# A change to a kernel

A Trainium2 kernel in raw Bass. Each change is traced through the code before it is run; then its result is given, and at the end why.

## The inputs

From the reference program:

~~~python
kernel_name = 'mk_cond_seq_d2_seqx_r4_045e4b'
~~~

The reference program's inputs, by name, type and shape:

~~~text
x: float32 [32, 256, 256]
cond_256: float32 [32, 64]
L0_cond_norm_w: float32 [256, 64]
L0_cond_up_w: float32 [2048, 256]
L0_cond_down_w: float32 [256, 1024]
L1_cond_Wd: float32 [128, 256]
L1_cond_bd: float32 [128]
L1_cond_Wu: float32 [256, 128]
L1_cond_bu: float32 [256]
L1_cond_Wdd: float32 [32768, 64]
L1_cond_bdd: float32 [32768]
L1_cond_Wdu: float32 [32768, 64]
L1_cond_bdu: float32 [32768]
~~~

## The kernel

This version passes the check below.

~~~python
from contextlib import ExitStack
import concourse.bass as bass
from concourse import mybir
F32 = mybir.dt.float32
F16 = mybir.dt.float16
BF16 = mybir.dt.bfloat16
I32 = mybir.dt.int32
ALU = mybir.AluOpType
ACT = mybir.ActivationFunctionType
AX = mybir.AxisListType
P = 128
B, S, D = 32, 256, 256
C = 64
FF = 1024
BN = 128
TPB = S // P
NT = B * TPB
KD = D // P
JF = FF // P
NC = FF // 512
DELTA_SCALE = 0.1
RMS_EPS = 1e-6
QUANT_EPS = 1e-5
QMAX = 127.0
ROUND = 1.5 * 2.0 ** 23
RSQRT_GUESS = float(0x5F3759DF)
GCH = 16
BCH = 8
CHUNK = GCH * P
NGC = P // GCH
NBK = P // BCH
NGEN = 2 * NGC
GENERATED = 2 * NGEN
U_SCALE = 256.0
W_SCALE = 256.0
C_SCALE = 16.0
A_SCALE = 256.0
XT_SLOTS = 2
XN_SLOTS = 4
QT_SLOTS = 3
AM_SLOTS = 8
X1_SLOTS = 20
X1N_SLOTS = 4
X1T_SLOTS = 3
AD_SLOTS = 3
OUT_SLOTS = 2
N_SMALL = 6
N_NEWTON = 11
DOWN = 3
END = NT + 9
def adapter_step(b):
    if b >= B - 4:
        return (NT + 1, NT + 2, NT + 3, NT + 5)[b - B + 4]
    return max(2 * b + 10, NGEN + 4 + (3 * b + 1) // 2)
ADAPT = [adapter_step(b) for b in range(B)]
def sequences(s, lead):
    return [b for b in range(B) if ADAPT[b] - lead == s]
def split_tiles(s):
    return [2 * b + i for b in range(B) for i in range(TPB) if ADAPT[b] - 4 + i == s]
def pool_cols(q):
    return 768 if q < 2 else 1152
def after(engine, semaphore, count):
    if count > 0:
        engine.wait_ge(semaphore, count)
def build(nc, xT, xn, condT, norm_wT, up_wT, down_wT, WdT, bd, WuT, bu, WddT, bddT, WduT, bduT, out):
    with ExitStack() as ctx:
        def sb(name, shape, dt):
            return ctx.enter_context(nc.sbuf_tensor(name, shape, dt))
        def sem(name):
            return ctx.enter_context(nc.semaphore(name))
        ones = sb("ones", [P, P], F32)
        zero = sb("zero", [P, 1], F32)
        threehalf = sb("threehalf", [P, TPB], F32)
        warm = sb("warm", [P, 1], F32)
        cond2 = sb("cond2", [P, B], F32)
        cdiag_hi = sb("cdiag_hi", [P, 2, B], F16)
        cdiag_lo = sb("cdiag_lo", [P, 2, B], F16)
        normw = sb("normw", [C, D], F32)
        scaleT = sb("scaleT", [P, KD, B], F32)
        stage = sb("stage", [P, 2, CHUNK], F32)
        wsplit = sb("wsplit", [P, 2, 2, CHUNK], F16)
        up_hi = sb("up_hi", [P, NC, KD, 2, 512], F16)
        up_lo = sb("up_lo", [P, NC, KD, 2, 512], F16)
        tern = sb("tern", [P, JF, D], BF16)
        wsum = sb("wsum", [P, 4], F32)
        base = sb("base", [P, 2, 256], F32)
        bias_raw = sb("bias_raw", [P, 2, 256], F32)
        adapt = sb("adapt", [P, 2, B, 256], F32)
        raw_up = adapt[:, 1].rearrange("p b m -> p (b m)")[:, 0:NC * 2048].rearrange(
            "p (c k n) -> p c k n", c=NC, k=KD)
        bd_col = sb("bd_col", [P, 1], F32)
        bu_row = sb("bu_row", [1, D], F32)
        bu_hi = sb("bu_hi", [1, D], F16)
        bu_lo = sb("bu_lo", [1, D], F16)
        scale_row = sb("scale_row", [1, P], F16)
        xT_s = sb("xT_s", [P, XT_SLOTS, KD, S], F32)
        xn_s = sb("xn_s", [P, XN_SLOTS, TPB, D], F32)
        xs_hi = sb("xs_hi", [P, 2, KD, S], F16)
        xs_lo = sb("xs_lo", [P, 2, KD, S], F16)
        sq_junk = sb("sq_junk", [P, TPB, D], BF16)
        ssum = sb("ssum", [P, XN_SLOTS, TPB], F32)
        nwt = sb("nwt", [P, 4, TPB], F32)
        rms = sb("rms", [P, XN_SLOTS, TPB], F32)
        amax = sb("amax", [P, AM_SLOTS, 4], F32)
        gel = sb("gel", [P, NC, 512], F32)
        hid = sb("hid", [P, 2, FF], F32)
        qn = sb("qn", [P, 2, FF], BF16)
        qT = sb("qT", [P, QT_SLOTS, JF, P], BF16)
        x1 = sb("x1", [P, X1_SLOTS, D], F32)
        raw_down = x1[:, 0:JF].rearrange("p s d -> p (s d)")
        x1n = sb("x1n", [P, X1N_SLOTS, 2, D], F16)
        x1T = sb("x1T", [P, X1T_SLOTS, 2 * KD, TPB, P], F16)
        ad_hi = sb("ad_hi", [P, AD_SLOTS, 2, 256], F16)
        ad_lo = sb("ad_lo", [P, AD_SLOTS, 2, 256], F16)
        mid = sb("mid", [P, S], F32)
        mid_hi = sb("mid_hi", [P, S], F16)
        mid_lo = sb("mid_lo", [P, S], F16)
        out_s = sb("out_s", [P, OUT_SLOTS, TPB, D], F32)
        bank = [ctx.enter_context(nc.psum_tensor(f"bank{i}", [P, 512], F32)) for i in range(8)]
        u_val = [bank[0], bank[2]]
        u_gate = [bank[1], bank[3]]
        y_ps = bank[4]
        mid_ps = bank[7]
        gen_ps = [bank[5], bank[6], bank[7]]
        out_ps = [bank[5], bank[6]]
        sum_ps = y_ps[:, 0:1]
        ld_cond = sem("ld_cond")
        ld_small = sem("ld_small")
        ld_stage = [sem(f"ld_stage{i}") for i in range(2)]
        ld_up = [sem(f"ld_up{i}") for i in range(NC * KD)]
        ld_down = sem("ld_down")
        ld_xT = [sem(f"ld_xT{i}") for i in range(XT_SLOTS)]
        ld_xn = [sem(f"ld_xn{i}") for i in range(XN_SLOTS)]
        const_ready = sem("const_ready")
        cdiag_ready = sem("cdiag_ready")
        scale_full = sem("scale_full")
        scale_ready = sem("scale_ready")
        up_hi_ready = sem("up_hi_ready")
        up_ready = sem("up_ready")
        absum_ready = sem("absum_ready")
        absum_full = sem("absum_full")
        tern_ready = sem("tern_ready")
        base_ready = sem("base_ready")
        w_scaled = sem("w_scaled")
        w_hi_p = sem("w_hi_p")
        w_hi_v = sem("w_hi_v")
        w_lo_v = sem("w_lo_v")
        w_lo_p = sem("w_lo_p")
        gen_full = sem("gen_full")
        gen_done = sem("gen_done")
        xs_hi_done = sem("xs_hi_done")
        xs_done = sem("xs_done")
        sq_done = sem("sq_done")
        ms_done = sem("ms_done")
        guess_done = sem("guess_done")
        newton = sem("newton")
        rms_done = sem("rms_done")
        u_full = sem("u_full")
        gelu_done = sem("gelu_done")
        hid_done = sem("hid_done")
        amax_done = sem("amax_done")
        amax127_done = sem("amax127_done")
        qscale_done = sem("qscale_done")
        deq_done = sem("deq_done")
        q_done = sem("q_done")
        qn_done = sem("qn_done")
        turn = sem("turn")
        qT_done = [sem(f"qT_done{i}") for i in range(QT_SLOTS)]
        y_full = sem("y_full")
        x1_done = sem("x1_done")
        x1_hi_done = sem("x1_hi_done")
        x1_lo_done = sem("x1_lo_done")
        x1T_done = [sem(f"x1T_done{i}") for i in range(X1N_SLOTS)]
        ad_hi_done = sem("ad_hi_done")
        ad_done = sem("ad_done")
        mid_full = sem("mid_full")
        relu_done = sem("relu_done")
        mid_done = sem("mid_done")
        o_full = sem("o_full")
        bu_ready = sem("bu_ready")
        out_done = sem("out_done")
        stored = [sem(f"stored{i}") for i in range(OUT_SLOTS)]
        def up_part(part, c, k):
            return part[:, c, k].rearrange("p v f -> p (v f)")
        def slot_count(n, slots):
            return 16 * (n // slots + 1)
        def ad_views(b, w):
            src = adapt[:, w, b, :].rearrange("p (x h m) -> p h x m", h=2, x=NBK)
            hi, lo = (part[:, b % AD_SLOTS, w].rearrange("p (h x m) -> p h x m", h=2, x=NBK) for part in (ad_hi, ad_lo))
            return src, hi, lo
        block = ctx.enter_context(nc.Block())
        @block.sync
        def _(sp):
            def load_x(b):
                after(sp, xs_done, b - XT_SLOTS + 1)
                sp.dma_start(xT_s[:, b % XT_SLOTS], xT[b]).then_inc(ld_xT[b % XT_SLOTS], 16)
                after(sp, x1_done, (b - XN_SLOTS + 1) * TPB)
                sp.dma_start(xn_s[:, b % XN_SLOTS], xn[b]).then_inc(ld_xn[b % XN_SLOTS], 16)
            def load_chunk(q):
                after(sp, w_lo_v, q - 1)
                after(sp, w_lo_p, q - 1)
                src, at = (WddT, q) if q < NGC else (WduT, q - NGC)
                sp.dma_start(stage[:, q % 2, :], src[:, at * CHUNK:(at + 1) * CHUNK]).then_inc(ld_stage[q % 2], 16)
            def transpose_q(t):
                sp.wait_ge(qn_done, t + 1)
                after(sp, y_full, t - QT_SLOTS + 1)
                sp.sem_inc(turn)
                sp.dma_start(qT[:, t % QT_SLOTS], qn[:, t % 2], transpose=True).then_inc(qT_done[t % QT_SLOTS], 16)
            def transpose_x1(t):
                sp.wait_ge(x1_lo_done, t + 1)
                after(sp, mid_full, t // TPB - X1T_SLOTS + 1)
                sp.sem_inc(turn)
                sp.dma_start(x1T[:, t // TPB % X1T_SLOTS, :, t % TPB], x1n[:, t % X1N_SLOTS].rearrange("p h d -> p (h d)"),
                             transpose=True).then_inc(x1T_done[t % X1N_SLOTS], 16)
            def store(b):
                sp.wait_ge(out_done, b + 1)
                sp.dma_start(out[b], out_s[:, b % OUT_SLOTS]).then_inc(stored[b % OUT_SLOTS], 16)
            for half in range(2):
                sp.dma_start(cond2[half * C:(half + 1) * C, :], condT).then_inc(ld_cond, 16)
            sp.dma_start(normw[:], norm_wT).then_inc(ld_cond, 16)
            for n in range(NC * KD):
                sp.dma_start(raw_up[:, n // KD, n % KD], up_wT[:, n // KD, n % KD]).then_inc(ld_up[n], 16)
                if n == 0:
                    load_x(0)
            load_chunk(0)
            for i, (w, b) in enumerate(((WdT, bddT), (WuT, bduT))):
                sp.dma_start(base[:, i, :], w).then_inc(ld_small, 16)
                sp.dma_start(bias_raw[:, i, :], b).then_inc(ld_small, 16)
            sp.dma_start(bd_col[:], bd).then_inc(ld_small, 16)
            sp.dma_start(bu_row[:], bu).then_inc(ld_small, 16)
            load_x(1)
            sp.dma_start(raw_down, down_wT).then_inc(ld_down, 16)
            load_chunk(1)
            for s in range(END):
                for t in split_tiles(s - 1):
                    transpose_x1(t)
                if 0 <= s - 1 < NT:
                    transpose_q(s - 1)
                for b in sequences(s, -2):
                    store(b)
                if s % TPB == 0 and s // TPB + 2 < B:
                    load_x(s // TPB + 2)
                if 2 <= s + 2 < NGEN:
                    load_chunk(s + 2)
            sp.wait_ge(turn, 2 * NT)
            for i in range(OUT_SLOTS):
                sp.wait_ge(stored[i], 16 * (B // OUT_SLOTS))
        @block.gpsimd
        def _(pool):
            nc.gpsimd.memset(threehalf[:], 1.5).then_inc(const_ready, 1)
            nc.gpsimd.memset(zero[:], 0.0).then_inc(const_ready, 1)
            nc.gpsimd.memset(cdiag_hi[:], 0.0).then_inc(const_ready, 1)
            nc.gpsimd.memset(cdiag_lo[:], 0.0).then_inc(const_ready, 1)
            nc.gpsimd.memset(ones[:], 1.0).then_inc(const_ready, 1)
            nc.gpsimd.memset(scale_row[:], A_SCALE).then_inc(const_ready, 1)
            def low_part(q):
                cols = slice(CHUNK - pool_cols(q), CHUNK)
                pool.wait_ge(w_hi_p, q + 1)
                nc.gpsimd.tensor_tensor(wsplit[:, q % 2, 1, cols], stage[:, q % 2, cols], wsplit[:, q % 2, 0, cols],
                                        ALU.subtract).then_inc(w_lo_p, 1)
            def rsqrt(b):
                nh, y, tmp = nwt[:, 1], nwt[:, 2], nwt[:, 3]
                pool.wait_ge(guess_done, b * 2 + 2)
                for n in range(3):
                    at = b * N_NEWTON + 4 * n
                    if n:
                        pool.wait_ge(newton, at)
                    nc.gpsimd.tensor_tensor(tmp, y, y, ALU.mult).then_inc(newton, 1)
                    pool.wait_ge(newton, at + 1)
                    nc.gpsimd.tensor_tensor(tmp, tmp, nh, ALU.mult).then_inc(newton, 1)
                    pool.wait_ge(newton, at + 2)
                    nc.gpsimd.tensor_tensor(tmp, tmp, threehalf[:], ALU.add).then_inc(newton, 1)
                    pool.wait_ge(newton, at + 3)
                    if n < 2:
                        nc.gpsimd.tensor_tensor(y, y, tmp, ALU.mult).then_inc(newton, 1)
                    else:
                        after(pool, hid_done, (b - XN_SLOTS + 1) * TPB * NC)
                        nc.gpsimd.tensor_tensor(rms[:, b % XN_SLOTS], y, tmp, ALU.mult).then_inc(rms_done, 1)
            def adapter_low(b):
                pool.wait_ge(ad_hi_done, b * 2 + 2)
                for w in range(2):
                    src, hi, lo = ad_views(b, w)
                    ins = nc.gpsimd.tensor_tensor(lo, src, hi, ALU.subtract)
                ins.then_inc(ad_done, 1)
            def middle_low(b):
                pool.wait_ge(relu_done, b * 2 + 2)
                nc.gpsimd.tensor_tensor(mid_lo[:], mid[:], mid_hi[:], ALU.subtract).then_inc(mid_done, 1)
            rsqrt(0)
            pool.wait_ge(ld_small, 16 * N_SMALL)
            nc.gpsimd.tensor_copy(bu_hi[:], bu_row[:]).then_inc(bu_ready, 1)
            pool.wait_ge(bu_ready, 1)
            nc.gpsimd.tensor_tensor(bu_lo[:], bu_row[:], bu_hi[:], ALU.subtract).then_inc(bu_ready, 1)
            for s in range(END):
                for b in sequences(s, -1):
                    middle_low(b)
                if s % TPB == 1 and s // TPB + 1 < B:
                    rsqrt(s // TPB + 1)
                for b in sequences(s, 2):
                    adapter_low(b)
                if s < NGEN:
                    low_part(s)
        @block.scalar
        def _(act):
            def high_part(q):
                act.wait_ge(ld_stage[q % 2], slot_count(q, 2))
                after(act, gen_full, 2 * q - 2)
                first, rest = slice(CHUNK - pool_cols(q), CHUNK), slice(0, CHUNK - pool_cols(q))
                nc.scalar.activation(stage[:, q % 2, first], stage[:, q % 2, first], ACT.Copy, scale=W_SCALE
                                     ).then_inc(w_scaled, 1)
                nc.scalar.activation(wsplit[:, q % 2, 0, rest], stage[:, q % 2, rest], ACT.Copy, scale=W_SCALE
                                     ).then_inc(w_hi_v, 1)
                act.wait_ge(w_scaled, q + 1)
                nc.scalar.copy(wsplit[:, q % 2, 0, first], stage[:, q % 2, first]).then_inc(w_hi_p, 1)
            def scaled_high(b):
                act.wait_ge(scale_ready, 1)
                act.wait_ge(ld_xT[b % XT_SLOTS], slot_count(b, XT_SLOTS))
                after(act, u_full, (b - 1) * TPB * NC)
                for k in range(KD):
                    nc.scalar.activation(xs_hi[:, b % 2, k], xT_s[:, b % XT_SLOTS, k], ACT.Copy,
                                         scale=scaleT[:, k, b:b + 1]).then_inc(xs_hi_done, 1)
            def squares(b):
                after(act, sq_done, b * TPB)
                act.wait_ge(ld_xn[b % XN_SLOTS], slot_count(b, XN_SLOTS))
                after(act, ms_done, b - XN_SLOTS + 1)
                for i in range(TPB):
                    nc.scalar.activation(sq_junk[:, i], xn_s[:, b % XN_SLOTS, i], ACT.Square,
                                         accum_out=ssum[:, b % XN_SLOTS, i:i + 1]).then_inc(sq_done, 1)
            def gelu(t, c):
                if c == 0 and t % TPB == 0:
                    act.wait_ge(rms_done, t // TPB + 1)
                after(act, hid_done, (t - 1) * NC + c + 1)
                act.wait_ge(u_full, t * NC + c + 1)
                nc.scalar.activation(gel[:, c], u_gate[c][:], ACT.Gelu,
                                     scale=rms[:, t // TPB % XN_SLOTS, t % TPB:t % TPB + 1]).then_inc(gelu_done, 1)
            def quantize(t):
                act.wait_ge(qscale_done, t + 1)
                nc.scalar.activation(hid[:, t % 2], hid[:, t % 2], ACT.Copy, bias=ROUND,
                                     scale=amax[:, t % AM_SLOTS, 2:3]).then_inc(q_done, 1)
            def quantized(t):
                act.wait_ge(q_done, t + 1)
                if t >= 2:
                    act.wait_ge(qT_done[(t - 2) % QT_SLOTS], slot_count(t - 2, QT_SLOTS))
                nc.scalar.activation(qn[:, t % 2], hid[:, t % 2], ACT.Copy, bias=-ROUND).then_inc(qn_done, 1)
            def residual_high(t):
                act.wait_ge(x1_done, t + 1)
                if t >= X1N_SLOTS:
                    act.wait_ge(x1T_done[t % X1N_SLOTS], slot_count(t - X1N_SLOTS, X1N_SLOTS))
                nc.scalar.copy(x1n[:, t % X1N_SLOTS, 0], x1[:, t % X1_SLOTS]).then_inc(x1_hi_done, 1)
            def relu(b):
                act.wait_ge(mid_full, b + 1)
                after(act, mid_done, b)
                after(act, o_full, b)
                for dst in (mid, mid_hi):
                    nc.scalar.activation(dst[:], mid_ps[:, 0:S], ACT.Relu, bias=bd_col[:, 0:1],
                                         scale=1.0 / A_SCALE).then_inc(relu_done, 1)
            act.wait_ge(const_ready, 2)
            nc.scalar.activation(warm[:], zero[:], ACT.Gelu)
            for n in range(NC * KD):
                act.wait_ge(ld_up[n], 16)
                nc.scalar.activation(up_part(up_hi, n // KD, n % KD), raw_up[:, n // KD, n % KD], ACT.Copy, scale=U_SCALE
                                     ).then_inc(up_hi_ready, 1)
                if n == 0:
                    scaled_high(0)
            squares(0)
            act.wait_ge(ld_small, 16 * N_SMALL)
            for s in range(END):
                for b in sequences(s, -1):
                    relu(b)
                if s < NT:
                    gelu(s, 0)
                if 0 <= s - 1 < NT:
                    quantize(s - 1)
                for t in split_tiles(s):
                    residual_high(t)
                if 0 <= s - 1 < NT:
                    quantized(s - 1)
                if s < NT:
                    gelu(s, 1)
                if s % TPB == 0 and s // TPB + 1 < B:
                    scaled_high(s // TPB + 1)
                    squares(s // TPB + 1)
                if s == 0:
                    act.wait_ge(ld_down, 16)
                    nc.scalar.activation(tern[:].rearrange("p j d -> p (j d)"), raw_down, ACT.Abs,
                                         accum_out=wsum[:, 0:1]).then_inc(absum_ready, 1)
                if s < NGEN:
                    high_part(s)
        @block.vector
        def _(dve):
            dve.wait_ge(scale_full, 1)
            nc.vector.tensor_scalar(scaleT[:], mid_ps[:, 0:KD * B].rearrange("p (k b) -> p k b", k=KD),
                                    1.0, None, ALU.add).then_inc(scale_ready, 1)
            dve.wait_ge(ld_cond, 16 * 3)
            dve.wait_ge(const_ready, 4)
            for half in range(2):
                rows = slice(half * C, (half + 1) * C)
                nc.vector.tensor_scalar(cdiag_hi[rows, half], cond2[rows], C_SCALE, None, ALU.mult
                                        ).then_inc(cdiag_ready, 1)
            for half in range(2):
                rows = slice(half * C, (half + 1) * C)
                dve.wait_ge(cdiag_ready, half + 1)
                nc.vector.scalar_tensor_tensor(out=cdiag_lo[rows, half], in0=cond2[rows], scalar=C_SCALE,
                                               in1=cdiag_hi[rows, half], op0=ALU.mult, op1=ALU.subtract
                                               ).then_inc(cdiag_ready, 1)
            def low_part(q):
                cols = slice(0, CHUNK - pool_cols(q))
                dve.wait_ge(w_hi_v, q + 1)
                nc.vector.scalar_tensor_tensor(out=wsplit[:, q % 2, 1, cols], in0=stage[:, q % 2, cols], scalar=W_SCALE,
                                               in1=wsplit[:, q % 2, 0, cols], op0=ALU.mult, op1=ALU.subtract
                                               ).then_inc(w_lo_v, 1)
            def evacuate(q, n):
                w = q // NGC
                at = (q % NGC * 2 + n) * 2 * BCH
                dve.wait_ge(gen_full, 2 * q + n + 1)
                nc.vector.scalar_tensor_tensor(
                    out=adapt[:, w, :, at:at + 2 * BCH].rearrange("p b m -> p m b"),
                    in0=gen_ps[(2 * q + n) % 3][:].rearrange("p (m b) -> p m b", b=B),
                    scalar=DELTA_SCALE * A_SCALE / (W_SCALE * C_SCALE),
                    in1=base[:, w, at:at + 2 * BCH].unsqueeze(2).to_broadcast([P, 2 * BCH, B]),
                    op0=ALU.mult, op1=ALU.add).then_inc(gen_done, 1)
            def ternary():
                dve.wait_ge(absum_full, 1)
                nc.vector.tensor_scalar(wsum[:, 1:2], sum_ps, 1.0 / (D * FF), QUANT_EPS, ALU.mult, ALU.max
                                        ).then_inc(tern_ready, 1)
                dve.wait_ge(tern_ready, 1)
                nc.vector.reciprocal(wsum[:, 2:3], wsum[:, 1:2]).then_inc(tern_ready, 1)
                dve.wait_ge(tern_ready, 2)
                nc.vector.tensor_scalar(raw_down, raw_down, wsum[:, 2:3], ROUND, ALU.mult, ALU.add
                                        ).then_inc(tern_ready, 1)
                dve.wait_ge(tern_ready, 3)
                nc.vector.tensor_scalar(raw_down, raw_down, ROUND + 1.0, ROUND - 1.0, ALU.min, ALU.max
                                        ).then_inc(tern_ready, 1)
                dve.wait_ge(tern_ready, 4)
                nc.vector.tensor_scalar(tern[:].rearrange("p j d -> p (j d)"), raw_down, ROUND, None,
                                        ALU.subtract).then_inc(tern_ready, 1)
            def scaled_low(b):
                dve.wait_ge(xs_hi_done, b * KD + KD)
                for k in range(KD):
                    ins = nc.vector.scalar_tensor_tensor(
                        out=xs_lo[:, b % 2, k], in0=xT_s[:, b % XT_SLOTS, k], scalar=scaleT[:, k, b:b + 1],
                        in1=xs_hi[:, b % 2, k], op0=ALU.mult, op1=ALU.subtract)
                ins.then_inc(xs_done, 1)
            def rsqrt_guess(b):
                dve.wait_ge(sq_done, b * TPB + TPB)
                after(dve, rms_done, b)
                nc.vector.tensor_scalar(nwt[:, 0], ssum[:, b % XN_SLOTS], U_SCALE ** 2 / D, RMS_EPS * U_SCALE ** 2,
                                        ALU.mult, ALU.add).then_inc(ms_done, 1)
                dve.wait_ge(ms_done, b + 1)
                nc.vector.tensor_scalar(nwt[:, 2].bitcast(I32), nwt[:, 0].bitcast(I32), -0.5, RSQRT_GUESS,
                                        ALU.mult, ALU.add).then_inc(guess_done, 1)
                nc.vector.tensor_scalar(nwt[:, 1], nwt[:, 0], -0.5, None, ALU.mult).then_inc(guess_done, 1)
            def gate(t, c):
                dve.wait_ge(gelu_done, t * NC + c + 1)
                if c == 0:
                    after(dve, qn_done, t - 1)
                nc.vector.scalar_tensor_tensor(
                    out=hid[:, t % 2, c * 512:(c + 1) * 512], in0=u_val[c][:],
                    scalar=rms[:, t // TPB % XN_SLOTS, t % TPB:t % TPB + 1], in1=gel[:, c],
                    op0=ALU.mult, op1=ALU.mult).then_inc(hid_done, 1)
            def quant_scale(t):
                a = amax[:, t % AM_SLOTS]
                dve.wait_ge(hid_done, t * NC + NC)
                nc.vector.tensor_reduce(a[:, 0:1], hid[:, t % 2], AX.X, ALU.max, apply_absolute_value=True
                                        ).then_inc(amax_done, 1)
                dve.wait_ge(amax_done, t + 1)
                nc.vector.tensor_scalar(a[:, 1:2], a[:, 0:1], QUANT_EPS, 1.0 / QMAX, ALU.max, ALU.mult
                                        ).then_inc(amax127_done, 1)
                dve.wait_ge(amax127_done, t + 1)
                nc.vector.reciprocal(a[:, 2:3], a[:, 1:2]).then_inc(qscale_done, 1)
            def dequantization(t):
                if t == 0:
                    dve.wait_ge(tern_ready, 5)
                dve.wait_ge(amax127_done, t + 1)
                a = amax[:, t % AM_SLOTS]
                nc.vector.tensor_scalar(a[:, 3:4], a[:, 1:2], wsum[:, 1:2], None, ALU.mult).then_inc(deq_done, 1)
            def residual(t):
                dve.wait_ge(y_full, t + 1)
                dve.wait_ge(deq_done, t + 1)
                if t >= X1_SLOTS:
                    dve.wait_ge(out_done, (t - X1_SLOTS) // TPB + 1)
                nc.vector.scalar_tensor_tensor(
                    out=x1[:, t % X1_SLOTS], in0=y_ps[:, 0:D], scalar=amax[:, t % AM_SLOTS, 3:4],
                    in1=xn_s[:, t // TPB % XN_SLOTS, t % TPB], op0=ALU.mult, op1=ALU.add).then_inc(x1_done, 1)
            def residual_low(t):
                dve.wait_ge(x1_hi_done, t + 1)
                parts = x1n[:, t % X1N_SLOTS]
                nc.vector.tensor_tensor(parts[:, 1], x1[:, t % X1_SLOTS], parts[:, 0], ALU.subtract
                                        ).then_inc(x1_lo_done, 1)
            def adapter_high(b):
                after(dve, o_full, b - AD_SLOTS + 1)
                if b == 0:
                    dve.wait_ge(gen_done, GENERATED)
                for w in range(2):
                    src, hi, _ = ad_views(b, w)
                    nc.vector.tensor_scalar(hi, src, 1.0, None, ALU.mult).then_inc(ad_hi_done, 1)
            def total(b):
                dve.wait_ge(o_full, b + 1)
                after(dve, stored[b % OUT_SLOTS], 16 * (b // OUT_SLOTS))
                first = b * TPB % X1_SLOTS
                nc.vector.scalar_tensor_tensor(
                    out=out_s[:, b % OUT_SLOTS].rearrange("p t d -> p (t d)"), in0=out_ps[b % 2][:], scalar=1.0 / A_SCALE,
                    in1=x1[:, first:first + TPB].rearrange("p t d -> p (t d)"), op0=ALU.mult, op1=ALU.add
                    ).then_inc(out_done, 1)
            for n in range(NC * KD):
                c, k = n // KD, n % KD
                dve.wait_ge(up_hi_ready, n + 1)
                nc.vector.scalar_tensor_tensor(out=up_part(up_lo, c, k), in0=raw_up[:, c, k], scalar=U_SCALE,
                                               in1=up_part(up_hi, c, k), op0=ALU.mult, op1=ALU.subtract
                                               ).then_inc(up_ready, 1)
                if n == 0:
                    scaled_low(0)
            rsqrt_guess(0)
            dve.wait_ge(ld_small, 16 * N_SMALL)
            nc.vector.scalar_tensor_tensor(out=base[:], in0=bias_raw[:], scalar=DELTA_SCALE, in1=base[:],
                                           op0=ALU.mult, op1=ALU.add).then_inc(base_ready, 1)
            dve.wait_ge(base_ready, 1)
            nc.vector.tensor_scalar(base[:], base[:], A_SCALE, None, ALU.mult).then_inc(base_ready, 1)
            dve.wait_ge(base_ready, 2)
            for s in range(END):
                if s % TPB == 1 and s // TPB + 1 < B:
                    rsqrt_guess(s // TPB + 1)
                if s < NT:
                    gate(s, 0)
                if 0 <= s - DOWN < NT:
                    dequantization(s - DOWN)
                    residual(s - DOWN)
                for b in sequences(s, -2):
                    total(b)
                if 2 <= s < NGEN + 2:
                    evacuate(s - 2, 0)
                    evacuate(s - 2, 1)
                if s == 1:
                    ternary()
                if s % TPB == 0 and s // TPB + 1 < B:
                    scaled_low(s // TPB + 1)
                for b in sequences(s, 2):
                    adapter_high(b)
                if s < NT:
                    gate(s, 1)
                    quant_scale(s)
                for t in split_tiles(s):
                    residual_low(t)
                if s < NGEN:
                    low_part(s)
        @block.tensor
        def _(pe):
            pe.wait_ge(ld_cond, 16 * 3)
            for k in range(KD):
                ins = nc.tensor.matmul(mid_ps[:, k * B:(k + 1) * B], normw[:, k * P:(k + 1) * P], cond2[0:C, :],
                                       start=True, stop=True)
            ins.then_inc(scale_full, 1)
            pe.wait_ge(cdiag_ready, 4)
            pe.wait_ge(scale_ready, 1)
            def up(t, c):
                after(pe, gelu_done, (t - 1) * NC + c + 1)
                after(pe, hid_done, (t - 1) * NC + c + 1)
                cols = slice(t % TPB * P, (t % TPB + 1) * P)
                for k in range(KD):
                    if t == 0:
                        pe.wait_ge(up_ready, c * KD + k + 1)
                    passes = ((xs_hi, up_hi), (xs_hi, up_lo), (xs_lo, up_hi))
                    for n, (a, w) in enumerate(passes):
                        for v, dst in enumerate((u_val[c], u_gate[c])):
                            ins = nc.tensor.matmul(dst[:], a[:, t // TPB % 2, k, cols], w[:, c, k, v, :],
                                                   start=(k == 0 and n == 0), stop=(k == KD - 1 and n == 2))
                ins.then_inc(u_full, 1)
            def down(t):
                if t == 0:
                    pe.wait_ge(tern_ready, 5)
                pe.wait_ge(qT_done[t % QT_SLOTS], slot_count(t, QT_SLOTS))
                after(pe, x1_done, t)
                for f in range(JF):
                    ins = nc.tensor.matmul(y_ps[:, 0:D], qT[:, t % QT_SLOTS, f], tern[:, f],
                                           start=(f == 0), stop=(f == JF - 1))
                ins.then_inc(y_full, 1)
            def generate(q):
                pe.wait_ge(w_lo_v, q + 1)
                pe.wait_ge(w_lo_p, q + 1)
                for n in range(2):
                    after(pe, gen_done, 2 * q + n - 2)
                    for m in range(BCH):
                        dst = gen_ps[(2 * q + n) % 3][:].rearrange("p (h m b) -> p m h b", h=2, m=BCH)[:, m]
                        cols = slice((n * BCH + m) * P, (n * BCH + m + 1) * P)
                        passes = ((0, cdiag_hi), (0, cdiag_lo), (1, cdiag_hi))
                        for k, (part, moving) in enumerate(passes):
                            ins = nc.tensor.matmul(dst, wsplit[:, q % 2, part, cols], moving[:],
                                                   start=(k == 0), stop=(k == len(passes) - 1))
                    ins.then_inc(gen_full, 1)
            def middle(b):
                for i in range(TPB):
                    t = b * TPB + i
                    pe.wait_ge(x1T_done[t % X1N_SLOTS], slot_count(t, X1N_SLOTS))
                pe.wait_ge(ad_done, b + 1)
                after(pe, relu_done, b * 2)
                for k in range(KD):
                    passes = ((ad_hi, 0), (ad_hi, 1), (ad_lo, 0))
                    for n, (w, part) in enumerate(passes):
                        x1k = x1T[:, b % X1T_SLOTS, part * KD + k].rearrange("p t q -> p (t q)")
                        ins = nc.tensor.matmul(mid_ps[:, 0:S], w[:, b % AD_SLOTS, 0, k * P:(k + 1) * P], x1k,
                                               start=(k == 0 and n == 0), stop=(k == KD - 1 and n == 2))
                ins.then_inc(mid_full, 1)
            def output(b):
                pe.wait_ge(mid_done, b + 1)
                after(pe, out_done, b - 1)
                if b == 0:
                    pe.wait_ge(const_ready, 6)
                    pe.wait_ge(bu_ready, 2)
                for i in range(TPB):
                    dst = out_ps[b % 2][:, i * D:(i + 1) * D]
                    for n, row in enumerate((bu_hi, bu_lo)):
                        nc.tensor.matmul(dst, scale_row[:], row[:], start=(n == 0), stop=False)
                    passes = ((mid_hi, ad_hi), (mid_hi, ad_lo), (mid_lo, ad_hi))
                    for n, (a, w) in enumerate(passes):
                        ins = nc.tensor.matmul(dst, a[:, i * P:(i + 1) * P], w[:, b % AD_SLOTS, 1],
                                               start=False, stop=(n == 2))
                ins.then_inc(o_full, 1)
            for s in range(END):
                if s < NT:
                    if s % TPB == 0:
                        pe.wait_ge(xs_done, s // TPB + 1)
                    up(s, 0)
                if s == 1:
                    pe.wait_ge(const_ready, 5)
                    pe.wait_ge(absum_ready, 1)
                    nc.tensor.matmul(sum_ps, ones[:], wsum[:, 0:1], start=True, stop=True).then_inc(absum_full, 1)
                if 0 <= s - DOWN < NT:
                    down(s - DOWN)
                if s < NT:
                    up(s, 1)
                if 1 <= s < NGEN + 1:
                    generate(s - 1)
                for b in sequences(s, -1):
                    output(b)
                for b in sequences(s, 0):
                    middle(b)
def kernel(x, cond_256, L0_cond_norm_w, L0_cond_up_w, L0_cond_down_w, L1_cond_Wd, L1_cond_bd, L1_cond_Wu,
           L1_cond_bu, L1_cond_Wdd, L1_cond_bdd, L1_cond_Wdu, L1_cond_bdu):
    import numpy as np
    import concourse.bacc as bacc
    from concourse.bass_utils import run_bass_kernel_spmd
    lay = np.ascontiguousarray
    x = np.asarray(x)
    arrays = {
        "xT": lay(x.reshape(B, P, TPB, KD, P).transpose(0, 4, 3, 2, 1).reshape(B, P, KD, S)),
        "xn": lay(x.reshape(B, P, TPB, D)),
        "condT": lay(np.asarray(cond_256).T),
        "norm_wT": lay(np.asarray(L0_cond_norm_w).T),
        "up_wT": lay(np.asarray(L0_cond_up_w).reshape(2, NC, 512, KD, P).transpose(4, 1, 3, 0, 2).reshape(P, NC, KD, 1024)),
        "down_wT": lay(np.asarray(L0_cond_down_w).reshape(D, JF, P).transpose(2, 1, 0).reshape(P, JF * D)),
        "WdT": lay(np.asarray(L1_cond_Wd).reshape(NBK, BCH, KD, P).transpose(3, 0, 2, 1).reshape(P, 256)),
        "bd": lay(np.asarray(L1_cond_bd).reshape(BN, 1)),
        "WuT": lay(np.asarray(L1_cond_Wu).reshape(2, NBK, BCH, BN).transpose(3, 1, 0, 2).reshape(BN, 256)),
        "bu": lay(np.asarray(L1_cond_bu).reshape(1, D)),
        "WddT": lay(np.asarray(L1_cond_Wdd).reshape(BN, KD, P, C).transpose(1, 3, 0, 2).reshape(P, BN * P)),
        "bddT": lay(np.asarray(L1_cond_bdd).reshape(NBK, BCH, KD, P).transpose(3, 0, 2, 1).reshape(P, 256)),
        "WduT": lay(np.asarray(L1_cond_Wdu).reshape(2, P, BN, C).transpose(0, 3, 1, 2).reshape(P, P * BN)),
        "bduT": lay(np.asarray(L1_cond_bdu).reshape(2, NBK, BCH, BN).transpose(3, 1, 0, 2).reshape(BN, 256)),
    }
    nc = bacc.Bacc("TRN2", target_bir_lowering=False, num_devices=1)
    args = [nc.dram_tensor(f"in_{n}", a.shape, F32, kind="ExternalInput").ap() for n, a in arrays.items()]
    args.append(nc.dram_tensor("out_0", (B, P, TPB, D), F32, kind="ExternalOutput").ap())
    build(nc, *args)
    r = run_bass_kernel_spmd(nc, [{f"in_{n}": a for n, a in arrays.items()}], core_ids=[0])
    return r.results[0]["out_0"].reshape(B, S, D)
~~~

## The check

Each version is built for the chip and then run in the instruction-level simulator with its race detector on. The run must end, and the outputs must be finite and agree with the reference within bounds. A version can fail by a data race, a semaphore race, a deadlock, NaN or inf, wrong values, a read of memory that it has not written, or a refusal by the build. The simulator fills memory that was never written with NaN and refuses most reads of bytes that still belong to an earlier tile.

## Change 1, to the kernel above

~~~diff
--- before.py
+++ after.py
@@ -89,10 +89,10 @@
         raw_up = adapt[:, 1].rearrange("p b m -> p (b m)")[:, 0:NC * 2048].rearrange(
             "p (c k n) -> p c k n", c=NC, k=KD)
         bd_col = sb("bd_col", [P, 1], F32)
-        bu_row = sb("bu_row", [1, D], F32)
-        bu_hi = sb("bu_hi", [1, D], F16)
-        bu_lo = sb("bu_lo", [1, D], F16)
-        scale_row = sb("scale_row", [1, P], F16)
+        bu_rows = sb("bu_rows", [64, D], F32)
+        bu_half = sb("bu_half", [64, D], F16)
+        bu_split = sb("bu_split", [64, D], F16)
+        scale_rows = sb("scale_rows", [64, P], F16)
         xT_s = sb("xT_s", [P, XT_SLOTS, KD, S], F32)
         xn_s = sb("xn_s", [P, XN_SLOTS, TPB, D], F32)
         xs_hi = sb("xs_hi", [P, 2, KD, S], F16)
@@ -227,7 +227,7 @@
                 sp.dma_start(base[:, i, :], w).then_inc(ld_small, 16)
                 sp.dma_start(bias_raw[:, i, :], b).then_inc(ld_small, 16)
             sp.dma_start(bd_col[:], bd).then_inc(ld_small, 16)
-            sp.dma_start(bu_row[:], bu).then_inc(ld_small, 16)
+            sp.dma_start(bu_rows[:], bu.to_broadcast([64, D])).then_inc(ld_small, 16)
             load_x(1)
             sp.dma_start(raw_down, down_wT).then_inc(ld_down, 16)
             load_chunk(1)
@@ -252,7 +252,8 @@
             nc.gpsimd.memset(cdiag_hi[:], 0.0).then_inc(const_ready, 1)
             nc.gpsimd.memset(cdiag_lo[:], 0.0).then_inc(const_ready, 1)
             nc.gpsimd.memset(ones[:], 1.0).then_inc(const_ready, 1)
-            nc.gpsimd.memset(scale_row[:], A_SCALE).then_inc(const_ready, 1)
+            nc.gpsimd.memset(scale_rows[:], A_SCALE).then_inc(const_ready, 1)
+            nc.gpsimd.memset(bu_split[:], 0.0).then_inc(const_ready, 1)
             def low_part(q):
                 cols = slice(CHUNK - pool_cols(q), CHUNK)
                 pool.wait_ge(w_hi_p, q + 1)
@@ -287,9 +288,6 @@
                 nc.gpsimd.tensor_tensor(mid_lo[:], mid[:], mid_hi[:], ALU.subtract).then_inc(mid_done, 1)
             rsqrt(0)
             pool.wait_ge(ld_small, 16 * N_SMALL)
-            nc.gpsimd.tensor_copy(bu_hi[:], bu_row[:]).then_inc(bu_ready, 1)
-            pool.wait_ge(bu_ready, 1)
-            nc.gpsimd.tensor_tensor(bu_lo[:], bu_row[:], bu_hi[:], ALU.subtract).then_inc(bu_ready, 1)
             for s in range(END):
                 for b in sequences(s, -1):
                     middle_low(b)
@@ -516,6 +514,11 @@
             dve.wait_ge(base_ready, 1)
             nc.vector.tensor_scalar(base[:], base[:], A_SCALE, None, ALU.mult).then_inc(base_ready, 1)
             dve.wait_ge(base_ready, 2)
+            nc.vector.tensor_copy(bu_half[:], bu_rows[:]).then_inc(bu_ready, 1)
+            dve.wait_ge(bu_ready, 1)
+            dve.wait_ge(const_ready, 7)
+            nc.vector.tensor_copy(bu_split[0:1], bu_half[0:1]).then_inc(bu_ready, 1)
+            nc.vector.tensor_tensor(bu_split[32:33], bu_rows[32:33], bu_half[32:33], ALU.subtract).then_inc(bu_ready, 1)
             for s in range(END):
                 if s % TPB == 1 and s // TPB + 1 < B:
                     rsqrt_guess(s // TPB + 1)
@@ -603,12 +606,10 @@
                 pe.wait_ge(mid_done, b + 1)
                 after(pe, out_done, b - 1)
                 if b == 0:
-                    pe.wait_ge(const_ready, 6)
-                    pe.wait_ge(bu_ready, 2)
+                    pe.wait_ge(bu_ready, 3)
                 for i in range(TPB):
                     dst = out_ps[b % 2][:, i * D:(i + 1) * D]
-                    for n, row in enumerate((bu_hi, bu_lo)):
-                        nc.tensor.matmul(dst, scale_row[:], row[:], start=(n == 0), stop=False)
+                    nc.tensor.matmul(dst, scale_rows[:], bu_split[:], start=True, stop=False)
                     passes = ((mid_hi, ad_hi), (mid_hi, ad_lo), (mid_lo, ad_hi))
                     for n, (a, w) in enumerate(passes):
                         ins = nc.tensor.matmul(dst, a[:, i * P:(i + 1) * P], w[:, b % AD_SLOTS, 1],
~~~

### Trace

**Step 1, hunks in order.**
- Allocations: `bu_row`, `bu_hi`, `bu_lo` and `scale_row` (one partition each) become `bu_rows` [64, 256] F32, `bu_half` and `bu_split` [64, 256] F16, and `scale_rows` [64, 128] F16.
- SP: the `bu` load goes to 64 partitions through `bu.to_broadcast([64, D])`, still on `ld_small`.
- Pool: the memset of `scale_rows` remains the sixth `const_ready` increment; a memset of `bu_split` becomes the seventh.
- Pool: the two `bu_hi`/`bu_lo` instructions and their `bu_ready` wait go.
- DVE: after `base_ready` 2, three instructions on `bu_half` and `bu_split`, three `bu_ready` increments, and waits on `bu_ready` 1 and `const_ready` 7.
- PE: the waits `const_ready` 6 and `bu_ready` 2 become `bu_ready` 3; two K=1 matmuls per half become one K=64 matmul with `start=True`.

**Step 2, allocation and names.** Does SBUF grow? Free bytes per partition were 1024 + 512 + 512 + 256 and are still 1024 + 512 + 512 + 256. A one-row tensor already reserves its bytes on every partition, so the layout keeps its size. Are old names left over? `bu_row` stood in the allocation, the SP load and the Pool pair; `bu_hi` and `bu_lo` in the Pool pair and the PE loop; `scale_row` in the memset and the PE loop. Each of those lines was replaced or deleted, and the host argument `bu` keeps its name.

**Step 3, the broadcast load.** `bu` is a DRAM view of shape (1, 256), from `"bu": lay(np.asarray(L1_cond_bu).reshape(1, D))`. Broadcasting the size-1 leading dim gives a step of 0 with count 64 on the source. Is that a legal DMA? The Trainium skill's DMA page warns against a destination that names an element twice, and says that a source may repeat. The destination is 64 distinct partitions of 1024 contiguous bytes, with no cast, on an SP queue. Both slowest dims are 64, so 16 engines carry it. Every row of `bu_rows` then holds the same 256 values.

The count on `ld_small` is two loads for each of two weights, plus `bd`, plus `bu`: 6 × 16 = 96 = `16 * N_SMALL`. DVE passes `dve.wait_ge(ld_small, 16 * N_SMALL)` before `base`, hence before the first read of `bu_rows`. Only the full sum of all six loads meets 96.

**Step 4, `const_ready`.** The increments are threehalf 1, zero 2, cdiag_hi 3, cdiag_lo 4, ones 5, scale_rows 6, bu_split 7. The waits are ACT 2, DVE 4, PE 5 and now DVE 7. The first five memsets keep their positions, so the lower waits name the same buffers. Seven is the total, so the new wait needs all seven to complete. Could it block? The memsets stand at the head of Pool's stream with no wait in front, so 7 is always reached.

**Step 5, the three DVE instructions.**
`nc.vector.tensor_copy(bu_half[:], bu_rows[:])` reads 64 loaded rows and rounds to F16; `bu_ready` goes to 1.
`dve.wait_ge(bu_ready, 1)` covers the same-engine read-after-write, which the VectorE page says the drain alone does not make safe.
The copy `bu_split[0:1] <- bu_half[0:1]` then reads completed bytes, and the subtract reads `bu_rows[32:33]` and `bu_half[32:33]`, both complete.

Does the subtract mix partitions? Inputs and output all start at partition 32, one quadrant, so the two-input hang condition is not formed. F32 minus F16 into F16 has legal dtypes for SBUF operands. Does the zero memset land after these writes? `const_ready` 7 is waited for before both. Do copy and subtract conflict with each other? Partition 0 against partition 32, with common sources only read: no overlap. Nothing rewrites any of the three buffers later.

**Step 6, `bu_ready` and PE.** All increments now come from DVE: 1, 2, 3. DVE is strict FIFO, and 3 is the total, so `pe.wait_ge(bu_ready, 3)` needs copy, row 0 and row 32 all finished. Is the `scale_rows` memset still ordered before PE, with the wait on 6 removed? DVE passed `const_ready` 7, which includes it, before issuing the instructions that raise `bu_ready` to 2 and 3. The chain memset, DVE wait, DVE increment, PE wait closes it. The same chain covers the zeros of `bu_split`.

**Step 7, deadlock.** Pool's `rsqrt(0)` needs `guess_done` 2 from `rsqrt_guess(0)`, which is before the new DVE lines. Pool still has `pool.wait_ge(ld_small, 16 * N_SMALL)`, met by SP with no dependency on `bu_ready`. PE's wait comes at `output(0)`. `adapter_step(0)` is max(10, 16 + 4 + 0) = 20, so output runs at s = 21, long after DVE's preamble. No cycle forms.

**Step 8, the matmul.** `nc.tensor.matmul(dst, scale_rows[:], bu_split[:], start=True, stop=False)`: stationary [64, 128], moving [64, 256], output [128, 256] F32 in half a bank; both operands start at partition 0 and are F16. K=64 also occurs in the cond matmul with `normw`. The sum over rows is 256·hi (row 0) + 256·lo (row 32) + 62 rows of 256·0. It equals the earlier pair of products. Are unwritten rows read? The memset covers all 64 rows of both operands, so no NaN enters.

Flags: for i=0 this start clears the bank's bits, and three further matmuls accumulate on columns 0–255. For i=1 a second start clears the bits of the bank again. Does that harm the first half? Its group has already ended with n == 2, and a start clears bits and not data; columns 0–255 keep their sums. At b=0, b=15 and b=31 the banks are 5, 6 and 6, with `after(pe, out_done, b - 1)` guarding reuse as printed. Later b values need no further `bu` wait because those operands stay constant.

**Step 9, weighing.** No fault was found. The riskiest new access is PE's read of `scale_rows`, whose direct wait was removed; `dve.wait_ge(const_ready, 7)` in front of the `bu_ready` increments 2 and 3 closes it. What remains uncertain is only the builder's handling of `to_broadcast` on a DRAM view, which the printed lines do not contradict. The forecast is a pass.

Verdict before the run: it passes the check (chance of passing: 93 in 100).

### Result

The version passed the check. It also gave the right result on a Trainium2 chip.

## Why change 1 passed

A near version failed with a data race:

~~~text
RaceCondition: Serialization hazard (Pool instruction with Q7 core 0 reading SBUF partitions 32-47 then Pool instruction with Q7 core 2 reading SBUF partitions 32-47): the earlier instruction is Pool instruction #29 and engine Pool is only synchronized with Pool instructions through #25 when the current instruction issues; two Q7 cores both reading, or both writing, the same 16 SBUF partitions at the same time can corrupt data and hang the Pool engine (seen on trn2 hardware). Make the Pool engine wait for the earlier instruction's completion before it issues the current one.
Earlier instruction:
[cut]
~~~

From that version to this one (the hunks that bear on the fault; 2 others are left out):

~~~diff
--- before.py
+++ after.py
@@ -289,11 +289,4 @@
             rsqrt(0)
             pool.wait_ge(ld_small, 16 * N_SMALL)
-            nc.gpsimd.tensor_copy(bu_half[:], bu_rows[:]).then_inc(bu_ready, 1)
-            pool.wait_ge(bu_ready, 1)
-            pool.wait_ge(const_ready, 7)
-            for i in range(TPB):
-                nc.gpsimd.tensor_copy(bu_split[0:1, i], bu_half[0:1]).then_inc(bu_ready, 1)
-                nc.gpsimd.tensor_tensor(bu_split[32:33, i], bu_rows[32:33], bu_half[32:33], ALU.subtract
-                                        ).then_inc(bu_ready, 1)
             for s in range(END):
                 for b in sequences(s, -1):
@@ -522,4 +515,9 @@
             nc.vector.tensor_scalar(base[:], base[:], A_SCALE, None, ALU.mult).then_inc(base_ready, 1)
             dve.wait_ge(base_ready, 2)
+            nc.vector.tensor_copy(bu_half[:], bu_rows[:]).then_inc(bu_ready, 1)
+            dve.wait_ge(bu_ready, 1)
+            dve.wait_ge(const_ready, 7)
+            nc.vector.tensor_copy(bu_split[0:1], bu_half[0:1]).then_inc(bu_ready, 1)
+            nc.vector.tensor_tensor(bu_split[32:33], bu_rows[32:33], bu_half[32:33], ALU.subtract).then_inc(bu_ready, 1)
             for s in range(END):
                 if s % TPB == 1 and s // TPB + 1 < B:
~~~

The risky place is the split of `bu` at partition 32. The near version did it on Pool: `nc.gpsimd.tensor_tensor(bu_split[32:33, i], ...)` reads `bu_rows[32:33]` and `bu_half[32:33]`. By the message, two Q7 cores reading the same 16 SBUF partitions at once is a hazard, and Pool needs a wait on the earlier instruction's completion. Cores are counted from the operand's start partition, so in that subtract core 0 reads 32-47. In any Pool instruction starting at 0 over 128 partitions, core 2 reads 32-47.

The message's tail is cut, so the pair is likely the last subtract and the first `low_part(0)`, which reads `stage` over 128 partitions. `low_part(0)` waits only on `w_hi_p`, and nothing makes Pool wait for the subtract's `bu_ready`.

This version does the split on `nc.vector`, in three instructions in place of the near version's five on Pool. Every Pool operand left starts at partition 0, so each 16-partition group keeps one core. On DVE, `dve.wait_ge(bu_ready, 1)` and `dve.wait_ge(const_ready, 7)` order the reads of `bu_half` and the overwrite of the zeros, and `pe.wait_ge(bu_ready, 3)` covers the matmul. The original Pool pair worked on `[1, D]` tensors at partition 0 and did not have this mapping conflict.

The trace in hindsight. The forecast was right. Steps 5 and 6 decided it: the DVE waits and the chain from the memsets through `const_ready` 7 to `bu_ready` 3. The recounts hold: 96 on `ld_small`, seven `const_ready` increments, `output(0)` at s = 21, 62 zero rows.

Nowhere is it asked whether a Pool operand starting at partition 32 would clash with one starting at 0, so the reason for moving the split off Pool is not reached; steps 5 and 7 only examine the version as it stands. Step 9's doubt about `to_broadcast` is settled: the build accepted it, and the chip result was right.

To carry over. Moving such work to DVE calls for rechecking the waits on each producer.
